# A change to a kernel

A Trainium2 kernel in raw Bass. Each change is traced through the code before it is run; then its result is given, and at the end why.

## The inputs

From the reference program:

~~~python
kernel_name = 'mk_adaln_d1_jaxref_r4_1a3681'
~~~

The reference program's inputs, by name, type and shape:

~~~text
L0_attn_x: float32 [1, 4096, 256]
L0_attn_Wq: float32 [16, 16, 16]
L0_attn_Wp: float32 [256, 256]
L0_attn_bp: float32 [256]
L0_ffn_ln_gamma: float32 [256]
L0_ffn_ln_beta: float32 [256]
L0_ffn_fc1_q: int32 [256, 1024]
L0_ffn_fc1_scales: float32 [2, 1024]
L0_ffn_fc1_bias: float32 [1024]
L0_ffn_fc2_q: int32 [1024, 256]
L0_ffn_fc2_scales: float32 [8, 256]
L0_ffn_fc2_bias: float32 [256]
L0_c: float32 [1, 256]
L0_wmod: float32 [256, 1536]
~~~

## The kernel

This version passes the check below. Parts that the changes do not touch are left out, as marked.

~~~python
import math
from contextlib import ExitStack
import concourse.bass as bass
from concourse import mybir
F32, F16, BF16, I32 = mybir.dt.float32, mybir.dt.float16, mybir.dt.bfloat16, mybir.dt.int32
ALU = mybir.AluOpType
ACT = mybir.ActivationFunctionType
AX = mybir.AxisListType
P = 128
BANK = 512
N, D = 4096, 256
H, E = 16, 16
F = 1024
EPS = 1e-5
TILES = N // P
HALF = N // 2
DC = D // P
FT = F // P
GT = BANK // P
G = N // BANK
E1 = E + 1
KEEP = E - 2
KAPPA_BITS = 13
KAPPA = float(1 << KAPPA_BITS)
REACH = 120.0
Q_HEADS = 4
Q_GROUPS = H // Q_HEADS
GROUPS = G * Q_GROUPS
STEPS = TILES // 2
PAIRS = STEPS * Q_HEADS
S_RING, P_RING, K_RING = 3, 12, 4
K_STEPS = STEPS // 4
K_PAIRS = K_STEPS * Q_HEADS
FILL_K, FILL_Q, FILL_SHIFT = 16 * 8, 16 * 8, 16 * 2
RSQRT_STEPS = 12
SIZES = [3] * 20 + [2] * 2
ENDS = [sum(SIZES[:r + 1]) for r in range(len(SIZES))]
STARTS = [0] + ENDS[:-1]
UNITS = [0, 0] + [2 - r % 2 for r in range(2, len(SIZES))]
WEIGHED = [sum(UNITS[:r + 1]) for r in range(len(SIZES))]
PLACE_ROUND = range(1, len(SIZES), 2)
SLOTS = len(PLACE_ROUND)
LEAD, E_RING = 12, 2
def vector_round(gg, r):
    if gg < Q_GROUPS:
        return r % 3 == 0 and (gg != 1 or r not in (6, 9, 12)) and r < 21
    busy = gg % Q_GROUPS == 0 and 11 <= r <= 18
    return (len(SIZES) * gg + r) % 4 == 0 and not busy
def emission():
    order, by_vector, taken, following = [], [], set(), 0
    for gg in range(GROUPS):
        for r in range(len(SIZES)):
            for i in range(SIZES[r]):
                early = len(order) + LEAD
                if i == 0 and vector_round(gg, r) and early < GROUPS * PAIRS and early not in taken:
                    order.append(early)
                    by_vector.append(True)
                    taken.add(early)
                    continue
                while following in taken:
                    following += 1
                order.append(following)
                by_vector.append(False)
                taken.add(following)
    return order, by_vector
ORDER, BY_VECTOR = emission()
PLACE = {n: e for e, n in enumerate(ORDER)}
TURN = [sum(BY_VECTOR[:e]) if BY_VECTOR[e] else e - sum(BY_VECTOR[:e]) for e in range(len(ORDER))]
SCALAR_PAIRS = [n for n, v in zip(ORDER, BY_VECTOR) if not v]
VECTOR_PAIRS = [n for n, v in zip(ORDER, BY_VECTOR) if v]
def before(pairs, n):
    return sum(m < n for m in pairs)
LEADING = 0.027068335493532315
A1, A0 = -2.201138356860696, 14.14638921401994
B1, B0 = 2.0441128129873114, 2.6635604066484397
FACTOR = 0x40000000 + round((LEADING * 64.0 - 1.0) * 2.0 ** 23)
TURN_ATT, PROJECT, TURN_Z2, UP, DOWN = 0, 2, 9, 11, 28
class Scope:
    def __init__(self, ctx, nc, stage):
        self.nc, self.stage, self.stack = nc, stage, ctx.enter_context(ExitStack())
    def take(self, name, words):
        return self.stack.enter_context(self.nc.sbuf_tensor(f"{self.stage}_{name}", [P, words], F32))[:, :]
    def banks(self, name, n):
        return self.stack.enter_context(self.nc.psum_tensor(f"{self.stage}_{name}", [P, n, BANK], F32))[:, :, :]
    def close(self):
        self.stack.close()
def wait(eng, semaphore, value):
    if value > 0:
        eng.wait_ge(semaphore, value)
def rsqrt(dve, y, v, work, step, n):
    shifted, square = work[:, 0, :], work[:, 1, :]
    v_eps = work[:, 2, :]
    k = n * RSQRT_STEPS
    dve.tensor_scalar(v_eps, v, EPS, None, ALU.add).then_inc(step, 1)
    dve.wait_ge(step, k + 1)
    dve.tensor_scalar(shifted.bitcast(I32), v_eps.bitcast(I32), 1, None, ALU.logical_shift_right).then_inc(step, 1)
    dve.wait_ge(step, k + 2)
    dve.tensor_scalar(y.bitcast(I32), shifted.bitcast(I32), -1.0, float(0x5F3759DF), ALU.mult, ALU.add).then_inc(step, 1)
    for i in range(3):
        dve.wait_ge(step, k + (3 + 3 * i))
        dve.tensor_tensor(square, y, y, ALU.mult).then_inc(step, 1)
        dve.wait_ge(step, k + (4 + 3 * i))
        dve.scalar_tensor_tensor(out=square, in0=square, scalar=-0.5, in1=v_eps, op0=ALU.mult, op1=ALU.mult).then_inc(step, 1)
        dve.wait_ge(step, k + (5 + 3 * i))
        dve.scalar_tensor_tensor(out=y, in0=square, scalar=1.5, in1=y, op0=ALU.add, op1=ALU.mult).then_inc(step, 1)
    dve.wait_ge(step, k + RSQRT_STEPS)
def adaln_layer(nc, x, wq_t, wp_t, bp, gamma, beta, fc1_q, fc1_s, fc1_b, fc2_q, fc2_s, fc2_b,
                c_in, wmod, eye, out):
    ctx = ExitStack()
    def sb(name, shape, dt=F32):
        return ctx.enter_context(nc.sbuf_tensor(name, shape, dt))
    def sem(name):
        return ctx.enter_context(nc.semaphore(name))
    with ctx:
        parts_dram = nc.dram_tensor("parts_dram", [2, D, N], F16, kind="Internal").ap()
        shift_dram = nc.dram_tensor("shift_dram", [2, H, N], F16, kind="Internal").ap()
# ... lines 117 to 120 left out
        w1 = sb("w1", [P, DC, F])
        w2 = sb("w2", [P, FT, D])
        wp = sb("wp", [P, DC, D])
# ... lines 124 to 215 left out
        def first_shifts(eng, half):
            for part in range(2):
                row = 64 * half + 62 + part
                eng.dma_start(asks[row:row + 1, :, :], shift_parts[0:H, part, 0, :]).then_inc(shift0_in, 16)
        def load_asks(eng, c, group):
            heads = slice(group * Q_HEADS, (group + 1) * Q_HEADS)
            of_head = parts_dram[:, heads.start * E:heads.stop * E, c * BANK:(c + 1) * BANK].rearrange("s (h e) n -> s e h n", e=E)
            for b in range(2):
                rows = asks[64 * b:64 * b + 64, heads, :]
                eng.dma_start(rows[0:E], of_head[0]).then_inc(q_in[group], 16)
                eng.dma_start(rows[E:2 * E], of_head[1]).then_inc(q_in[group], 16)
                eng.dma_start(rows[2 * E:3 * E], of_head[0]).then_inc(q_in[group], 16)
                eng.dma_start(rows[3 * E:3 * E + KEEP], of_head[1, 0:KEEP]).then_inc(q_in[group], 16)
        def load_shifts(eng, c, group):
            heads = slice(group * Q_HEADS, (group + 1) * Q_HEADS)
            for b in range(2):
                eng.dma_start(asks[64 * b + 62:64 * b + 64, heads, :],
                              shift_dram[:, heads, c * BANK:(c + 1) * BANK]).then_inc(q_in[group], 16)
        FILL_MAX = 16 * 6
        def load_fall(eng, head, slot):
            rows = bass.ds(head * E, E)
            def put(stack, first, parts, src):
                dst = stack[first * E:(first + parts) * E, bass.ds(slot, 1), :].rearrange("s a n -> s (a n)")
                eng.dma_start(dst, src).then_inc(max_stacks, 16)
            def part(s, times):
                return parts_dram[s:s + 1, rows, :].broadcast_to([times, E, N])
# ... lines 242 to 247 left out
        with nc.Block() as block:
# ... lines 249 to 261 left out
                def stored(g):
                    sp.wait_ge(parts_stored[g % 2], (g // 2 + 1) * 16 * DC)
# ... lines 264 to 295 left out
            def _(pool):
                pool.memset(ones, 1.0).then_inc(c_step, 1)
                pool.memset(values[:, :, :, E:E1], 1.0).then_inc(ones_set, 1)
                pool.wait_ge(ones_set, 1)
# ... lines 300 to 306 left out
                def to_features(g):
                    act.wait_ge(z_turned, g + 1)
                    wait(act, q_tok_mm, g - 1)
                    for k in range(DC):
                        last = act.activation(h_feat[:, g % 2, k, :], ps_turn[:, k, :], ACT.Identity,
                                              bias=mod_col[:, k:k + 1], scale=mod_col[:, 2 + k:3 + k])
                    last.then_inc(h_ready, 1)
# ... lines 314 to 340 left out
            def _(pe):
# ... lines 342 to 348 left out
                pe.wait_ge(const_in, 16)
                def turn(g):
                    pe.wait_ge(z_ready, g + 1)
                    wait(pe, h_ready, g)
                    for k in range(DC):
                        for t in range(GT):
                            last = pe.transpose(ps_turn[:, k, t * P:(t + 1) * P], z_tok[:, g % 2, t, k * P:(k + 1) * P], ident[:, :])
                    last.then_inc(z_turned, 1)
                def norms(g):
                    pe.wait_ge(sq_ready, g + 1)
                    q, b = g % 4, g // 4
                    for k in range(DC):
                        last = pe.matmul(ps_norm[32 * q:32 * q + 32, b, :], by_head[:, k, :], squares[:, k, :],
                                         start=(k == 0), stop=(k == DC - 1))
                    last.then_inc(norm_mm, 1)
# ... lines 364 to 370 left out
                for g in range(G):
# ... lines 372 to 378 left out
                    if g:
                        norms(g - 1)
                    pe.wait_ge(gains_ready, 1) if g == 0 else pe.wait_ge(v_copied, g)
                    for t in range(GT):
                        for k in range(DC):
# ... lines 384 to 433 left out
                def rstd_of(first, last, n):
                    dve.wait_ge(moments_done, last)
                    rsqrt(dve, rstd[:, first * GT:last * GT], moments[:, first * GT:last * GT, 1],
                          rsqrt_work[:, :, 0:(last - first) * GT], rstd_done, n)
                def normalise(g):
                    wait(dve, z_turned, g - 1)
                    for t in range(GT):
                        tile = g * GT + t
                        last = dve.tensor_scalar(z_tok[:, g % 2, t, :], x_in[:, tile, :],
                                                 moments[:, tile, 0:1], rstd[:, tile:tile + 1], ALU.subtract, ALU.mult)
                    last.then_inc(z_ready, 1)
                def split(g):
                    dve.wait_ge(part_hi, g + 1)
                    dve.scalar_tensor_tensor(out=q_parts[:, g % 2, 1, :], in0=ps_qf.rearrange("p k n -> p (k n)"), scalar=double_gain,
                                             in1=q_parts[:, g % 2, 0, :], op0=ALU.mult, op1=ALU.subtract).then_inc(part_lo, 1)
                def half_tops(b):
                    dve.wait_ge(norm_mm, 4 * b + 4)
                    dve.tensor_reduce(half_top[:, b:b + 1], ps_norm[:, b, :], AX.X, ALU.max).then_inc(top_step, 1)
# ... lines 452 to 570 left out
        def tok(name):
            return a.take(name, GT * D).rearrange("p (t d) -> p t d", t=GT)
        att, x1 = tok("att"), tok("x1")
        att_feat = a.take("att_feat", DC * BANK).rearrange("p (k n) -> p k n", k=DC)
        ffn_in = a.take("ffn_in", DC * BANK).rearrange("p (k n) -> p k n", k=DC)
# ... lines 576 to 594 left out
        ps_scores = a.banks("scores", 2 * S_RING)
        ps_sums, ps_out = a.banks("sums", 1)[:, 0, :], a.banks("out", 1)[:, 0, :]
        def held(n):
            turn = TURN[PLACE[n]]
            return exps[turn % E_RING] if BY_VECTOR[PLACE[n]] else probs[turn % P_RING]
        def wide(v):
            return v.unsqueeze(1).broadcast_to([P, GT, D])
        def load_x(eng, o):
            eng.dma_start(x1, x_v[:, o * GT:(o + 1) * GT, :]).then_inc(xn_in, 16)
        def store_y(eng, o, b):
            tiles = slice(o * GT + 2 * b, o * GT + 2 * b + 2)
            eng.dma_start(out_v[:, tiles, :], base[:, 2 * b:2 * b + 2, :]).then_inc(y_stored, 16)
        with nc.Block() as block:
            @block.sync
            def _(sp):
# ... lines 610 to 616 left out
                sp.dma_start(w2_int, fc2_q.rearrange("(k p) f -> p k f", p=P)).then_inc(weights_in, 16)
                sp.dma_start(wp[:, :, :], wp_t.rearrange("(k p) f -> p k f", p=P)).then_inc(weights_in, 16)
                sp.dma_start(w1_scale, fc1_s.partition_broadcast(P)).then_inc(weights_in, 16)
                sp.dma_start(w2_scale, fc2_s.partition_broadcast(P)).then_inc(weights_in, 16)
# ... lines 621 to 651 left out
            def _(act):
                scale = ctx.enter_context(act.register("exp_scale"))
                act.reg_load(scale, exp_scale[0:1, 0:1].bitcast(I32))
                def tanh(o, f):
                    act.wait_ge(half_ready, FT * o + f + 1)
                    wait(act, hidden_ready, FT * o + f - 1)
                    act.activation(half_tanh[:, f % 2, :], half_in[:, f % 2, :], ACT.Tanh).then_inc(tanh_done, 1)
                tanh_after = {}
                for f in range(FT):
                    group, place = divmod(UP + DC * f + DC - 1, SLOTS)
                    over, r = divmod(PLACE_ROUND[place] + 1, len(SIZES))
                    tanh_after[group + over, ENDS[r] - 1] = f
                for gg in range(GROUPS):
                    c, group = divmod(gg, Q_GROUPS)
                    for p in range(PAIRS):
                        e = gg * PAIRS + p
                        if not BY_VECTOR[e]:
                            turn, slot = TURN[e], e % S_RING
                            act.wait_ge(scores_ready, e + 1)
                            if turn >= P_RING:
                                act.wait_ge(steps_done, SCALAR_PAIRS[turn - P_RING] // Q_HEADS + 1)
                            act.activation(probs[turn % P_RING], ps_scores[:, 2 * slot:2 * slot + 2, :], ACT.Exp, scale=scale)\
                               .then_inc(exps_done, 1)
                        if c > 0 and (group, p) in tanh_after:
                            tanh(c - 1, tanh_after[group, p])
                for half in range(2):
                    cols = slice(half * D, (half + 1) * D)
                    act.wait_ge(tail_turned, half + 1)
                    for k in range(DC):
                        act.activation(ffn_in[:, k, cols], ps_scores[:, 4, k * D:(k + 1) * D], ACT.Identity,
                                       bias=beta_col[:, k:k + 1], scale=gamma_col[:, k:k + 1]).then_inc(tail_in, 1)
                    for f in range(FT):
                        act.wait_ge(tail_up, FT * half + f + 1)
                        act.activation(hidden[:, f, cols], ps_scores[:, f % 4, 0:D], ACT.Silu, bias=b1_col[:, f:f + 1]).then_inc(tail_hidden, 1)
            @block.tensor
            def _(pe):
# ... lines 688 to 690 left out
                def scores(e):
                    n = ORDER[e]
                    gg, p = divmod(n, PAIRS)
                    c, group = divmod(gg, Q_GROUPS)
                    j, hq = divmod(p, Q_HEADS)
                    part = n // K_PAIRS
                    if part not in key_parts:
                        key_parts.add(part)
                        pe.wait_ge(k_in[part % K_RING], FILL_K * (part // K_RING + 1))
                    if gg not in ask_groups:
                        ask_groups.add(gg)
                        pe.wait_ge(q_in[group], FILL_Q + (FILL_Q + FILL_SHIFT) * c)
                    if e >= S_RING:
                        pe.wait_ge(taken if BY_VECTOR[e - S_RING] else exps_done, TURN[e - S_RING] + 1)
                    for b in range(2):
                        rows, col = slice(64 * b, 64 * b + 64), (j % K_STEPS) * P
                        last = pe.matmul(ps_scores[:, 2 * (e % S_RING) + b, :], keys[rows, part % K_RING, hq, col:col + P],
                                         asks[rows, group * Q_HEADS + hq, :], start=True, stop=True)
                    last.then_inc(scores_ready, 1)
                def weigh(gg, unit):
                    j, b = divmod(unit, 2)
                    if unit == 0:
                        pe.wait_ge(sums_cleared, 1) if gg == 0 else pe.wait_ge(group_done, gg)
                    if b == 0:
                        pe.wait_ge(exps_done, before(SCALAR_PAIRS, gg * PAIRS + Q_HEADS * (j + 1)))
                        wait(pe, vector_exps, before(VECTOR_PAIRS, gg * PAIRS + Q_HEADS * (j + 1)))
                    for hq in range(Q_HEADS):
                        n = gg * PAIRS + Q_HEADS * j + hq
                        last = pe.matmul(ps_sums[32 * hq:32 * hq + E1, :], values[:, j + STEPS * b, (gg % Q_GROUPS) * Q_HEADS + hq, :],
                                         held(n)[:, b, :], start=(unit == 0), stop=(unit == 2 * STEPS - 1))
                    if b == 1:
                        last.then_inc(steps_done, 1)
                def by_columns(to, held, moved, start, stop):
                    for q in range(4):
                        last = pe.matmul(to[32 * q:32 * q + 32, :], held[:, 32 * q:32 * q + 32], moved, start=start, stop=stop)
                    return last
                def turn(bank, source):
                    for t in range(GT):
                        for q in range(4):
                            last = pe.matmul(bank[32 * q:32 * q + 32, t * P:(t + 1) * P],
                                             source(t)[:, 32 * q:32 * q + 32], ident[:, :], start=True, stop=True)
                    return last
                def turn_sums(gg):
                    pe.wait_ge(sums_copied, gg + 1)
                    turn(ps_sums, lambda t: sums_sb[:, t * P:(t + 1) * P]).then_inc(sums_turned, 1)
                def turn_att(o, k, bank):
                    turn(bank, lambda t: att[:, t, k * P:(k + 1) * P]).then_inc(att_turned, 1)
                def project(t, to):
                    for k in range(DC):
                        last = by_columns(to, att_feat[:, k, t * P:(t + 1) * P], wp[:, k, :], k == 0, k == DC - 1)
                    last.then_inc(proj_mm, 1)
                def turn_z2(k, bank):
                    turn(bank, lambda t: z2[:, t, k * P:(k + 1) * P]).then_inc(z2_turned, 1)
                def up(f, k, bank):
                    last = by_columns(bank, w1[:, k, f * P:(f + 1) * P], ffn_in[:, k, :], k == 0, k == DC - 1)
                    if k == DC - 1:
                        last.then_inc(up_mm, 1)
                def down(t, f, to):
                    last = by_columns(to, hidden[:, f, t * P:(t + 1) * P], w2[:, f, :], f == 0, f == FT - 1)
                    if f == FT - 1:
                        last.then_inc(down_mm, 1)
                def out_piece(o, s):
                    if TURN_ATT <= s < TURN_ATT + DC:
                        k = s - TURN_ATT
                        if k == 0:
                            wait(pe, y_ready, 2 * o)
                            pe.wait_ge(group_done, Q_GROUPS * o + 2)
                        else:
                            pe.wait_ge(af_ready, 2 * o + 1)
                            pe.wait_ge(group_done, Q_GROUPS * o + 4)
                        turn_att(o, k, ps_out)
                    elif PROJECT <= s < PROJECT + GT:
                        t = s - PROJECT
                        if t == 0:
                            pe.wait_ge(w_step, 4)
                            pe.wait_ge(af_ready, 2 * o + 2)
                        elif t == 2:
                            pe.wait_ge(x1_ready, 2 * o + 1)
                        project(t, ps_out[:, (t % 2) * D:(t % 2 + 1) * D])
                    elif TURN_Z2 <= s < TURN_Z2 + DC:
                        k = s - TURN_Z2
                        pe.wait_ge(z2_ready, o + 1) if k == 0 else pe.wait_ge(fi_ready, 2 * o + 1)
                        turn_z2(k, ps_out)
                    elif UP <= s < UP + DC * FT:
                        f, k = divmod(s - UP, DC)
                        if s == UP:
                            pe.wait_ge(w_step, 6 + FT)
                            pe.wait_ge(fi_ready, 2 * o + 2)
                        elif k == 0:
                            pe.wait_ge(half_ready, FT * o + f)
                        up(f, k, ps_out)
                    elif DOWN <= s < DOWN + GT * FT // 2:
                        t, pair = divmod(s - DOWN, FT // 2)
                        if s == DOWN:
                            pe.wait_ge(half_ready, FT * o + FT)
                        if t == 0:
                            pe.wait_ge(hidden_ready, FT * o + 2 * pair + 2)
                        elif t == 2 and pair == 0:
                            pe.wait_ge(y_ready, 2 * o + 1)
                        for f in (2 * pair, 2 * pair + 1):
                            down(t, f, ps_out[:, (t % 2) * D:(t % 2 + 1) * D])
                for gg in range(GROUPS):
                    c, group = divmod(gg, Q_GROUPS)
                    for r in range(len(SIZES)):
                        for p in range(STARTS[r], ENDS[r]):
                            scores(gg * PAIRS + p)
                        if r == 0 and gg > 0:
                            for unit in range(WEIGHED[-1], 2 * STEPS):
                                weigh(gg - 1, unit)
                        if r == 1 and gg > 0:
                            turn_sums(gg - 1)
                        for unit in range(WEIGHED[r] - UNITS[r], WEIGHED[r]):
                            weigh(gg, unit)
                        if r in PLACE_ROUND and c > 0:
                            out_piece(c - 1, group * SLOTS + r // 2)
                for unit in range(WEIGHED[-1], 2 * STEPS):
                    weigh(GROUPS - 1, unit)
                turn_sums(GROUPS - 1)
                o = G - 1
                pe.wait_ge(group_done, GROUPS)
                for k in range(DC):
                    turn_att(o, k, ps_scores[:, k, :])
                for t in range(GT):
                    if t == 0:
                        pe.wait_ge(af_ready, 2 * o + 2)
                    project(t, [ps_scores[:, 2, :], ps_out][t // 2][:, (t % 2) * D:(t % 2 + 1) * D])
                for half in range(2):
                    cols = slice(half * D, (half + 1) * D)
                    pe.wait_ge(z2_ready, o + half + 1)
                    wait(pe, tail_in, DC * half)
                    for k in range(DC):
                        for t in range(2):
                            last = by_columns(ps_scores[:, 4, k * D + t * P:k * D + (t + 1) * P],
                                              att[:, 2 * half + t, k * P:(k + 1) * P], ident[:, :], True, True)
                    last.then_inc(tail_turned, 1)
                    pe.wait_ge(tail_in, DC * (half + 1))
                    for f in range(FT):
                        wait(pe, tail_hidden, FT * half + f - 3)
                        for k in range(DC):
                            last = by_columns(ps_scores[:, f % 4, 0:D], w1[:, k, f * P:(f + 1) * P], ffn_in[:, k, cols],
                                              k == 0, k == DC - 1)
                        last.then_inc(tail_up, 1)
# ... lines 833 to 841 left out
            def _(dve):
                def copy_sums(gg):
                    dve.wait_ge(steps_done, STEPS * (gg + 1))
                    dve.tensor_copy(sums_sb, ps_sums).then_inc(sums_copied, 1)
                def divide(gg):
                    c, group = divmod(gg, Q_GROUPS)
                    turned = ps_sums.rearrange("p (t h e) -> p t h e", t=GT, h=Q_HEADS)
                    dve.wait_ge(sums_turned, gg + 1)
                    dve.reciprocal(inverse, turned[:, :, :, E]).then_inc(inverse_ready, 1)
                    dve.wait_ge(inverse_ready, gg + 1)
                    if c > 0 and group == 0:
                        dve.wait_ge(att_turned, 2 * c)
                    cols = slice(group * Q_HEADS * E, (group + 1) * Q_HEADS * E)
                    dve.tensor_tensor(att[:, :, cols].rearrange("p t (h e) -> p t h e", h=Q_HEADS), turned[:, :, :, 0:E],
                                      inverse.unsqueeze(3).broadcast_to([P, GT, Q_HEADS, E]), ALU.mult).then_inc(group_done, 1)
                def take_att(o, k, bank):
                    dve.wait_ge(att_turned, 2 * o + k + 1)
                    dve.tensor_copy(att_feat[:, k, :], bank).then_inc(af_ready, 1)
                def residual(o, b, bank):
                    dve.wait_ge(proj_mm, GT * o + 2 * b + 2)
                    if b == 0:
                        dve.wait_ge(xb_ready, o + 1)
                    dve.tensor_tensor(x1[:, 2 * b:2 * b + 2, :], bank.rearrange("p (t d) -> p t d", d=D),
                                      x1[:, 2 * b:2 * b + 2, :], ALU.add).then_inc(x1_ready, 1)
# ... lines 866 to 875 left out
                def first_norm(o):
                    dve.wait_ge(x1_ready, 2 * o + 2)
                    stats_of(x1, 0, 2 * o)
                    wait(dve, z2_turned, 2 * o)
                    for t in range(GT):
                        last = dve.tensor_scalar(z1[:, t, :], x1[:, t, :], mo2[:, 0, t, 0:1], rs2[:, 0, t:t + 1], ALU.subtract, ALU.mult)
                    last.then_inc(z1_ready, 1)
                def second_norm(o):
# ... lines 884 to 894 left out
                    for t in range(GT):
                        last = dve.tensor_scalar(z2[:, t, :], hid[:, t, :], mo2[:, 1, t, 0:1], rs2[:, 1, t:t + 1], ALU.subtract, ALU.mult)
                    last.then_inc(z2_ready, 1)
                def add_bias(o):
                    dve.wait_ge(xn_in, 16 * (o + 1))
                    dve.tensor_tensor(x1, x1, wide(bp_ga[:, :]), ALU.add).then_inc(xb_ready, 1)
                def finish_base(o):
                    dve.wait_ge(base_step, 3 * o + 1)
                    dve.tensor_tensor(base, base, wide(b2_gb[:, :]), ALU.add).then_inc(base_step, 1)
                    dve.wait_ge(base_step, 3 * o + 2)
                    dve.tensor_tensor(base, base, x1, ALU.add).then_inc(base_step, 1)
                def exp_step(d, i):
                    e = PLACE[VECTOR_PAIRS[d]]
                    slot, values_out = e % S_RING, exps[d % E_RING].rearrange("p b n -> p (b n)")
                    power_f = power.bitcast(F32)
                    if i == 0:
                        dve.wait_ge(scores_ready, e + 1)
                        wait(dve, exp_scaled, d)
                        if d == 0:
                            dve.wait_ge(scale_set, 1)
                        dve.tensor_scalar(power, ps_scores[:, 2 * slot:2 * slot + 2, :].rearrange("p b n -> p (b n)"),
                                          log2_scale, -120.0 * 2.0 ** 23, ALU.mult, ALU.max).then_inc(taken, 1)
                    elif i == 1:
                        dve.wait_ge(taken, d + 1)
                        wait(dve, vector_exps, d)
                        dve.tensor_scalar(fraction.bitcast(I32), power, 0x007FFFFF, 0x3E800000,
                                          ALU.bitwise_and, ALU.bitwise_or).then_inc(power_step, 1)
                    elif i == 2:
                        dve.wait_ge(power_step, 4 * d + 1)
                        dve.tensor_scalar(power, power, 0x7F800000, FACTOR,
                                          ALU.bitwise_and, ALU.bitwise_xor).then_inc(power_step, 1)
                    elif i == 3:
                        dve.wait_ge(power_step, 4 * d + 2)
                        if d >= E_RING:
                            dve.wait_ge(steps_done, VECTOR_PAIRS[d - E_RING] // Q_HEADS + 1)
                        dve.scalar_tensor_tensor(out=values_out, in0=fraction, scalar=A1 * 2.0 ** -2, in1=fraction,
                                                 op0=ALU.add, op1=ALU.mult).then_inc(power_step, 1)
                    elif i == 4:
                        dve.wait_ge(power_step, 4 * d + 3)
                        dve.scalar_tensor_tensor(out=fraction, in0=fraction, scalar=B1 * 2.0 ** -2, in1=fraction,
                                                 op0=ALU.add, op1=ALU.mult).then_inc(power_step, 1)
                    elif i == 5:
                        dve.wait_ge(power_step, 4 * d + 4)
                        dve.scalar_tensor_tensor(out=fraction, in0=fraction, scalar=B0 * 2.0 ** -4, in1=power_f,
                                                 op0=ALU.add, op1=ALU.mult).then_inc(exp_scaled, 1)
                    elif i == 6:
                        dve.wait_ge(exp_scaled, d + 1)
                        dve.scalar_tensor_tensor(out=values_out, in0=values_out, scalar=A0 * 2.0 ** -4, in1=fraction,
                                                 op0=ALU.add, op1=ALU.mult).then_inc(vector_exps, 1)
                def take_z2(o, k, bank):
                    dve.wait_ge(z2_turned, 2 * o + k + 1)
                    dve.tensor_scalar(ffn_in[:, k, :], bank, gamma_col[:, k:k + 1], beta_col[:, k:k + 1],
                                      ALU.mult, ALU.add).then_inc(fi_ready, 1)
                def take_up(o, f):
                    dve.wait_ge(up_mm, FT * o + f + 1)
                    dve.tensor_scalar(half_in[:, f % 2, :], ps_out, b1_col[:, f:f + 1], 0.5, ALU.add, ALU.mult).then_inc(half_ready, 1)
                def finish_hidden(o, f):
                    dve.wait_ge(tanh_done, FT * o + f + 1)
                    dve.scalar_tensor_tensor(out=hidden[:, f, :], in0=half_tanh[:, f % 2, :], scalar=1.0, in1=half_in[:, f % 2, :],
                                             op0=ALU.add, op1=ALU.mult).then_inc(hidden_ready, 1)
                def finish_y(o, b, bank):
                    dve.wait_ge(down_mm, GT * o + 2 * b + 2)
                    dve.wait_ge(base_step, 3 * o + 3)
                    dve.tensor_tensor(base[:, 2 * b:2 * b + 2, :], bank.rearrange("p (t d) -> p t d", d=D),
                                      base[:, 2 * b:2 * b + 2, :], ALU.add).then_inc(y_ready, 1)
                def after_piece(o, s):
                    if TURN_ATT <= s < TURN_ATT + DC:
                        take_att(o, s - TURN_ATT, ps_out)
                    elif s in (PROJECT + 1, PROJECT + 3):
                        b = (s - PROJECT) // 2
                        residual(o, b, ps_out)
                        if b == 1:
                            first_norm(o)
                            second_norm(o)
                    elif TURN_Z2 <= s < TURN_Z2 + DC:
                        take_z2(o, s - TURN_Z2, ps_out)
                    elif UP <= s < UP + DC * FT and (s - UP) % DC == DC - 1:
                        take_up(o, (s - UP) // DC)
                    elif s in (DOWN + FT - 1, DOWN + 2 * FT - 1):
                        finish_y(o, (s - DOWN) // FT, ps_out)
                def after_tanh(o, s):
                    if UP <= s < UP + DC * FT and (s - UP) % DC == DC - 1:
                        finish_hidden(o, (s - UP) // DC)
# ... lines 978 to 991 left out
                def weights():
                    dve.wait_ge(weights_in, 160)
                    dve.tensor_tensor(bp_ga[:, :], bp_ga[:, :], mod[:, 0, :], ALU.mult).then_inc(w_step, 1)
                    dve.tensor_tensor(b2_gb[:, :], b2_gb[:, :], sign[:, 0, :], ALU.mult).then_inc(w_step, 1)
                    for k in range(DC):
                        dve.tensor_tensor(wp[:, k, :], wp[:, k, :], mod[:, 0, :], ALU.mult).then_inc(w_step, 1)
                    dve.scalar_tensor_tensor(out=w1[:, :, :], in0=w1_int, scalar=-128.0, in1=w1_scale,
                                             op0=ALU.add, op1=ALU.mult).then_inc(w_step, 1)
                    dve.scalar_tensor_tensor(out=w2[:, :, :], in0=w2_int, scalar=-128.0, in1=w2_scale,
                                             op0=ALU.add, op1=ALU.mult).then_inc(w_step, 1)
                def gate_weights():
                    dve.wait_ge(w_step, 6)
                    for k in range(FT):
                        dve.tensor_tensor(w2[:, k, :], w2[:, k, :], sign[:, 0, :], ALU.mult).then_inc(w_step, 1)
                    dve.wait_ge(w_step, 6 + FT)
                exps_begun, exps_at = 0, {}
                for gg in range(GROUPS):
                    c, group = divmod(gg, Q_GROUPS)
                    for r in range(len(SIZES)):
                        now = len(SIZES) * gg + r
                        if r % 2 == 0 and c > 0 and (r > 0 or group > 0):
                            after_piece(c - 1, group * SLOTS + r // 2 - 1)
                        if BY_VECTOR[gg * PAIRS + STARTS[r]]:
                            exps_at[now] = exps_begun
                            exps_begun += 1
                            for i in (0, 1, 2):
                                exp_step(exps_at[now], i)
                        if r == 0 and gg > 0:
                            copy_sums(gg - 1)
                        if r == 1 and gg > 0:
                            divide(gg - 1)
                        if now - 1 in exps_at:
                            for i in (3, 4):
                                exp_step(exps_at[now - 1], i)
                        if now - 2 in exps_at:
                            for i in (5, 6):
                                exp_step(exps_at[now - 2], i)
                        if r % 2 == 1 and c > 0:
                            s = group * SLOTS + r // 2 - 1
                            if s > 0:
                                after_tanh(c - 1, s)
                        if (gg, r) == (1, 8):
                            weights()
                        if (gg, r) == (1, 12):
                            gate_weights()
                        if (group, r) == (0, 4) and c > 0:
                            add_bias(c - 1)
                        if (group, r) == (2, 9) and c > 0:
                            finish_base(c - 1)
                    if group == Q_GROUPS - 1 and c > 0:
                        after_piece(c - 1, Q_GROUPS * SLOTS - 1)
                add_bias(G - 1)
                copy_sums(GROUPS - 1)
                divide(GROUPS - 1)
                o = G - 1
                for k in range(DC):
                    take_att(o, k, ps_scores[:, k, :])
                def wide2(v):
                    return v.unsqueeze(1).broadcast_to([P, 2, D])
                def stats_of_half(src, half, r):
                    n = 2 * o + 2 * half + r
                    tiles = range(2 * half, 2 * half + 2)
                    for t in tiles:
                        last = dve.bn_stats(st2[:, t, :], src[:, t, :])
                    last.then_inc(n_stats, 1)
# ... lines 1057 to 1062 left out
                    rsqrt(dve, rs2[:, r, pair], mo2[:, r, pair, 1], rsqrt_work2[:, :, pair], n_rstd, n)
                def scaled_half(to, src, half, r):
                    for t in range(2 * half, 2 * half + 2):
                        last = dve.tensor_scalar(to[:, t, :], src[:, t, :], mo2[:, r, t, 0:1], rs2[:, r, t:t + 1], ALU.subtract, ALU.mult)
                    return last
                dve.wait_ge(z2_turned, 2 * o)
                dve.wait_ge(base_step, 3 * o)
                for half in range(2):
# ... lines 1071 to 1075 left out
                    dve.wait_ge(z1_ready, o + half + 1)
                    dve.tensor_tensor(hid[:, pair, :], z1[:, pair, :], wide2(mod[:, 2, :]), ALU.mult).then_inc(scaled, 1)
                    dve.wait_ge(scaled, o + half + 1)
                    dve.tensor_tensor(hid[:, pair, :], hid[:, pair, :], wide2(mod[:, 1, :]), ALU.add).then_inc(hid_ready, 1)
                    dve.wait_ge(hid_ready, o + half + 1)
                    stats_of_half(hid, half, 1)
                    scaled_half(att, hid, half, 1).then_inc(z2_ready, 1)
                dve.wait_ge(y_stored, 32 * o)
                for half in range(2):
                    pair = slice(2 * half, 2 * half + 2)
                    dve.tensor_tensor(base[:, pair, :], hid[:, pair, :], wide2(mod[:, 3, :]), ALU.mult).then_inc(tail_base, 1)
                    dve.wait_ge(tail_base, 3 * half + 1)
                    dve.tensor_tensor(base[:, pair, :], base[:, pair, :], wide2(b2_gb[:, :]), ALU.add).then_inc(tail_base, 1)
                    dve.wait_ge(tail_base, 3 * half + 2)
                    dve.tensor_tensor(base[:, pair, :], base[:, pair, :], x1[:, pair, :], ALU.add).then_inc(tail_base, 1)
                    dve.wait_ge(tail_base, 3 * half + 3)
                    dve.wait_ge(tail_down, half + 1)
                    dve.tensor_tensor(base[:, pair, :], [ps_scores[:, 5, :], ps_out][half].rearrange("p (t d) -> p t d", d=D),
                                      base[:, pair, :], ALU.add).then_inc(y_ready, 1)
_INS = ['L0_attn_x', 'L0_attn_Wq', 'L0_attn_Wp', 'L0_attn_bp', 'L0_ffn_ln_gamma', 'L0_ffn_ln_beta', 'L0_ffn_fc1_q',
        'L0_ffn_fc1_scales', 'L0_ffn_fc1_bias', 'L0_ffn_fc2_q', 'L0_ffn_fc2_scales', 'L0_ffn_fc2_bias', 'L0_c', 'L0_wmod']
def kernel(**inputs):
# ... lines 1098 to 1107 left out
    args = [nc.dram_tensor(name, a.shape, mybir.dt.from_np(a.dtype), kind="ExternalInput").ap() for name, a in arrays.items()]
    out = nc.dram_tensor("out", (1, N, D), F32, kind="ExternalOutput").ap()
# ... lines 1110 to 1113 left out
~~~

## The check

Each version is built for the chip and then run in the instruction-level simulator with its race detector on. The run must end, and the outputs must be finite and agree with the reference within bounds. A version can fail by a data race, a semaphore race, a deadlock, NaN or inf, wrong values, a read of memory that it has not written, or a refusal by the build. The simulator fills memory that was never written with NaN and refuses most reads of bytes that still belong to an earlier tile. The race detector takes semaphore waits and drains, with what follows from them, as order. Queue order serves between TensorE's matmuls and transposes, except in the row-tile case below; on another engine it does not order a compute instruction's write after an earlier compute instruction's read, whatever the distance. It also counts as data races, when nothing orders them, two engines on one PSUM bank and 32-partition quadrant, reads included; two matmuls from different row tiles of one tiling mode into one bank and quadrant; and two Pool instructions in which different Q7 cores both read or both write the same 16 partitions, the cores being counted from each operand's start partition. A wait on an engine's compute instruction covers its earlier compute instructions. Most reads of SBUF or PSUM bytes last written under another tensor's name are refused, padding included.

## Change 1, to the kernel above

~~~diff
--- before.py
+++ after.py
@@ -33,24 +33,24 @@
 K_PAIRS = K_STEPS * Q_HEADS
 FILL_K, FILL_Q, FILL_SHIFT = 16 * 8, 16 * 8, 16 * 2
 RSQRT_STEPS = 12
-SIZES = [3] * 20 + [2] * 2
-ENDS = [sum(SIZES[:r + 1]) for r in range(len(SIZES))]
-STARTS = [0] + ENDS[:-1]
-UNITS = [0, 0] + [2 - r % 2 for r in range(2, len(SIZES))]
-WEIGHED = [sum(UNITS[:r + 1]) for r in range(len(SIZES))]
-PLACE_ROUND = range(1, len(SIZES), 2)
+ROUND = 2
+ROUNDS = PAIRS // ROUND
+LATE = 2
+UNITS = [0] * 4 + [2 if r in (9, 21) else 1 for r in range(4, ROUNDS)]
+WEIGHED = [sum(UNITS[:r + 1]) for r in range(ROUNDS)]
+PLACE_ROUND = [r for r in range(2, ROUNDS) if r % 4 != 1][:22]
 SLOTS = len(PLACE_ROUND)
 LEAD, E_RING = 12, 2
 def vector_round(gg, r):
     if gg < Q_GROUPS:
-        return r % 3 == 0 and (gg != 1 or r not in (6, 9, 12)) and r < 21
-    busy = gg % Q_GROUPS == 0 and 11 <= r <= 18
-    return (len(SIZES) * gg + r) % 4 == 0 and not busy
+        return (ROUNDS * gg + r) % 5 == 0 and (gg != 1 or r < 15)
+    busy = gg % Q_GROUPS == 0 and 15 <= r <= 28
+    return (ROUNDS * gg + r) % 7 == 0 and not busy
 def emission():
     order, by_vector, taken, following = [], [], set(), 0
     for gg in range(GROUPS):
-        for r in range(len(SIZES)):
-            for i in range(SIZES[r]):
+        for r in range(ROUNDS):
+            for i in range(ROUND):
                 early = len(order) + LEAD
                 if i == 0 and vector_round(gg, r) and early < GROUPS * PAIRS and early not in taken:
                     order.append(early)
@@ -74,7 +74,7 @@
 A1, A0 = -2.201138356860696, 14.14638921401994
 B1, B0 = 2.0441128129873114, 2.6635604066484397
 FACTOR = 0x40000000 + round((LEADING * 64.0 - 1.0) * 2.0 ** 23)
-TURN_ATT, PROJECT, TURN_Z2, UP, DOWN = 0, 2, 9, 11, 28
+TURN_ATT, PROJECT, TURN_Z2, UP, DOWN = 0, 2, 10, 12, 28
 class Scope:
     def __init__(self, ctx, nc, stage):
         self.nc, self.stage, self.stack = nc, stage, ctx.enter_context(ExitStack())
@@ -658,9 +658,8 @@
                     act.activation(half_tanh[:, f % 2, :], half_in[:, f % 2, :], ACT.Tanh).then_inc(tanh_done, 1)
                 tanh_after = {}
                 for f in range(FT):
-                    group, place = divmod(UP + DC * f + DC - 1, SLOTS)
-                    over, r = divmod(PLACE_ROUND[place] + 1, len(SIZES))
-                    tanh_after[group + over, ENDS[r] - 1] = f
+                    group, place = divmod(2 * (UP + DC * f + DC - 1) + 1, SLOTS)
+                    tanh_after[group, ROUND * (PLACE_ROUND[place] + 2) - 1] = f
                 for gg in range(GROUPS):
                     c, group = divmod(gg, Q_GROUPS)
                     for p in range(PAIRS):
@@ -724,8 +723,8 @@
                     for q in range(4):
                         last = pe.matmul(to[32 * q:32 * q + 32, :], held[:, 32 * q:32 * q + 32], moved, start=start, stop=stop)
                     return last
-                def turn(bank, source):
-                    for t in range(GT):
+                def turn(bank, source, tiles=range(GT)):
+                    for t in tiles:
                         for q in range(4):
                             last = pe.matmul(bank[32 * q:32 * q + 32, t * P:(t + 1) * P],
                                              source(t)[:, 32 * q:32 * q + 32], ident[:, :], start=True, stop=True)
@@ -733,87 +732,93 @@
                 def turn_sums(gg):
                     pe.wait_ge(sums_copied, gg + 1)
                     turn(ps_sums, lambda t: sums_sb[:, t * P:(t + 1) * P]).then_inc(sums_turned, 1)
-                def turn_att(o, k, bank):
-                    turn(bank, lambda t: att[:, t, k * P:(k + 1) * P]).then_inc(att_turned, 1)
-                def project(t, to):
-                    for k in range(DC):
-                        last = by_columns(to, att_feat[:, k, t * P:(t + 1) * P], wp[:, k, :], k == 0, k == DC - 1)
-                    last.then_inc(proj_mm, 1)
-                def turn_z2(k, bank):
-                    turn(bank, lambda t: z2[:, t, k * P:(k + 1) * P]).then_inc(z2_turned, 1)
-                def up(f, k, bank):
-                    last = by_columns(bank, w1[:, k, f * P:(f + 1) * P], ffn_in[:, k, :], k == 0, k == DC - 1)
+                def turn_att(k, bank, tiles=range(GT)):
+                    last = turn(bank, lambda t: att[:, t, k * P:(k + 1) * P], tiles)
+                    if GT - 1 in tiles:
+                        last.then_inc(att_turned, 1)
+                def project(t, k, to):
+                    last = by_columns(to, att_feat[:, k, t * P:(t + 1) * P], wp[:, k, :], k == 0, k == DC - 1)
                     if k == DC - 1:
+                        last.then_inc(proj_mm, 1)
+                def turn_z2(k, bank, tiles):
+                    last = turn(bank, lambda t: z2[:, t, k * P:(k + 1) * P], tiles)
+                    if GT - 1 in tiles:
+                        last.then_inc(z2_turned, 1)
+                def up(f, k, half, bank):
+                    cols = slice(half * D, (half + 1) * D)
+                    last = by_columns(bank[:, cols], w1[:, k, f * P:(f + 1) * P], ffn_in[:, k, cols], k == 0, k == DC - 1)
+                    if k == DC - 1 and half == 1:
                         last.then_inc(up_mm, 1)
                 def down(t, f, to):
                     last = by_columns(to, hidden[:, f, t * P:(t + 1) * P], w2[:, f, :], f == 0, f == FT - 1)
                     if f == FT - 1:
                         last.then_inc(down_mm, 1)
-                def out_piece(o, s):
+                def out_half(o, h):
+                    s, half = divmod(h, 2)
                     if TURN_ATT <= s < TURN_ATT + DC:
                         k = s - TURN_ATT
-                        if k == 0:
+                        if h == 0:
                             wait(pe, y_ready, 2 * o)
                             pe.wait_ge(group_done, Q_GROUPS * o + 2)
-                        else:
+                        elif half == 0:
                             pe.wait_ge(af_ready, 2 * o + 1)
                             pe.wait_ge(group_done, Q_GROUPS * o + 4)
-                        turn_att(o, k, ps_out)
+                        turn_att(k, ps_out, range(2 * half, 2 * half + 2))
                     elif PROJECT <= s < PROJECT + GT:
                         t = s - PROJECT
-                        if t == 0:
+                        if half == 0 and t == 0:
                             pe.wait_ge(w_step, 4)
                             pe.wait_ge(af_ready, 2 * o + 2)
-                        elif t == 2:
+                        elif half == 0 and t == 2:
                             pe.wait_ge(x1_ready, 2 * o + 1)
-                        project(t, ps_out[:, (t % 2) * D:(t % 2 + 1) * D])
+                        project(t, half, ps_out[:, (t % 2) * D:(t % 2 + 1) * D])
                     elif TURN_Z2 <= s < TURN_Z2 + DC:
                         k = s - TURN_Z2
-                        pe.wait_ge(z2_ready, o + 1) if k == 0 else pe.wait_ge(fi_ready, 2 * o + 1)
-                        turn_z2(k, ps_out)
+                        if half == 0:
+                            pe.wait_ge(z2_ready, o + 1) if k == 0 else pe.wait_ge(fi_ready, 2 * o + 1)
+                        turn_z2(k, ps_out, range(2 * half, 2 * half + 2))
                     elif UP <= s < UP + DC * FT:
-                        f, k = divmod(s - UP, DC)
-                        if s == UP:
+                        f, step = divmod(h - 2 * UP, 2 * DC)
+                        if h == 2 * UP:
                             pe.wait_ge(w_step, 6 + FT)
                             pe.wait_ge(fi_ready, 2 * o + 2)
-                        elif k == 0:
+                        elif step == 0:
                             pe.wait_ge(half_ready, FT * o + f)
-                        up(f, k, ps_out)
+                        up(f, step % DC, step // DC, ps_out)
                     elif DOWN <= s < DOWN + GT * FT // 2:
-                        t, pair = divmod(s - DOWN, FT // 2)
-                        if s == DOWN:
+                        t, f = divmod(h - 2 * DOWN, FT)
+                        if h == 2 * DOWN:
                             pe.wait_ge(half_ready, FT * o + FT)
                         if t == 0:
-                            pe.wait_ge(hidden_ready, FT * o + 2 * pair + 2)
-                        elif t == 2 and pair == 0:
+                            pe.wait_ge(hidden_ready, FT * o + f + 1)
+                        elif t == 2 and f == 0:
                             pe.wait_ge(y_ready, 2 * o + 1)
-                        for f in (2 * pair, 2 * pair + 1):
-                            down(t, f, ps_out[:, (t % 2) * D:(t % 2 + 1) * D])
+                        down(t, f, ps_out[:, (t % 2) * D:(t % 2 + 1) * D])
                 for gg in range(GROUPS):
                     c, group = divmod(gg, Q_GROUPS)
-                    for r in range(len(SIZES)):
-                        for p in range(STARTS[r], ENDS[r]):
+                    for r in range(ROUNDS):
+                        for p in range(ROUND * r, ROUND * r + ROUND):
                             scores(gg * PAIRS + p)
-                        if r == 0 and gg > 0:
-                            for unit in range(WEIGHED[-1], 2 * STEPS):
-                                weigh(gg - 1, unit)
-                        if r == 1 and gg > 0:
-                            turn_sums(gg - 1)
+                        if r < LATE and gg > 0:
+                            weigh(gg - 1, WEIGHED[-1] + r)
                         for unit in range(WEIGHED[r] - UNITS[r], WEIGHED[r]):
                             weigh(gg, unit)
                         if r in PLACE_ROUND and c > 0:
-                            out_piece(c - 1, group * SLOTS + r // 2)
+                            out_half(c - 1, group * SLOTS + PLACE_ROUND.index(r))
+                        if r == LATE and gg > 0:
+                            turn_sums(gg - 1)
                 for unit in range(WEIGHED[-1], 2 * STEPS):
                     weigh(GROUPS - 1, unit)
                 turn_sums(GROUPS - 1)
                 o = G - 1
                 pe.wait_ge(group_done, GROUPS)
                 for k in range(DC):
-                    turn_att(o, k, ps_scores[:, k, :])
+                    turn_att(k, ps_scores[:, k, :])
                 for t in range(GT):
                     if t == 0:
                         pe.wait_ge(af_ready, 2 * o + 2)
-                    project(t, [ps_scores[:, 2, :], ps_out][t // 2][:, (t % 2) * D:(t % 2 + 1) * D])
+                    for k in range(DC):
+                        project(t, k, [ps_scores[:, 2, :], ps_out][t // 2][:, (t % 2) * D:(t % 2 + 1) * D])
                 for half in range(2):
                     cols = slice(half * D, (half + 1) * D)
                     pe.wait_ge(z2_ready, o + half + 1)
@@ -903,7 +908,7 @@
                     dve.tensor_tensor(base, base, wide(b2_gb[:, :]), ALU.add).then_inc(base_step, 1)
                     dve.wait_ge(base_step, 3 * o + 2)
                     dve.tensor_tensor(base, base, x1, ALU.add).then_inc(base_step, 1)
-                def exp_step(d, i):
+                def exp_of(d, i):
                     e = PLACE[VECTOR_PAIRS[d]]
                     slot, values_out = e % S_RING, exps[d % E_RING].rearrange("p b n -> p (b n)")
                     power_f = power.bitcast(F32)
@@ -1004,42 +1009,45 @@
                     for k in range(FT):
                         dve.tensor_tensor(w2[:, k, :], w2[:, k, :], sign[:, 0, :], ALU.mult).then_inc(w_step, 1)
                     dve.wait_ge(w_step, 6 + FT)
-                exps_begun, exps_at = 0, {}
+                begun, begun_at = 0, {}
                 for gg in range(GROUPS):
                     c, group = divmod(gg, Q_GROUPS)
-                    for r in range(len(SIZES)):
-                        now = len(SIZES) * gg + r
-                        if r % 2 == 0 and c > 0 and (r > 0 or group > 0):
-                            after_piece(c - 1, group * SLOTS + r // 2 - 1)
-                        if BY_VECTOR[gg * PAIRS + STARTS[r]]:
-                            exps_at[now] = exps_begun
-                            exps_begun += 1
-                            for i in (0, 1, 2):
-                                exp_step(exps_at[now], i)
-                        if r == 0 and gg > 0:
+                    for r in range(ROUNDS):
+                        now = ROUNDS * gg + r
+                        if r - 1 in PLACE_ROUND and c > 0:
+                            h = group * SLOTS + PLACE_ROUND.index(r - 1)
+                            if h % 2 == 1:
+                                after_piece(c - 1, h // 2)
+                        if BY_VECTOR[ROUND * now]:
+                            begun_at[now] = begun
+                            begun += 1
+                            for i in (0, 1):
+                                exp_of(begun_at[now], i)
+                        if r == LATE and gg > 0:
                             copy_sums(gg - 1)
-                        if r == 1 and gg > 0:
+                        if r == LATE + 1 and gg > 0:
                             divide(gg - 1)
-                        if now - 1 in exps_at:
-                            for i in (3, 4):
-                                exp_step(exps_at[now - 1], i)
-                        if now - 2 in exps_at:
-                            for i in (5, 6):
-                                exp_step(exps_at[now - 2], i)
-                        if r % 2 == 1 and c > 0:
-                            s = group * SLOTS + r // 2 - 1
-                            if s > 0:
-                                after_tanh(c - 1, s)
-                        if (gg, r) == (1, 8):
+                        for ago, steps in ((1, (2, 3)), (2, (4, 5)), (3, (6,))):
+                            if now - ago in begun_at:
+                                for i in steps:
+                                    exp_of(begun_at[now - ago], i)
+                        if r - 3 in PLACE_ROUND and c > 0:
+                            h = group * SLOTS + PLACE_ROUND.index(r - 3)
+                            if h % 2 == 1:
+                                after_tanh(c - 1, h // 2)
+                        if (gg, r) == (1, 18):
                             weights()
-                        if (gg, r) == (1, 12):
+                        if (gg, r) == (1, 24):
                             gate_weights()
-                        if (group, r) == (0, 4) and c > 0:
+                        if (group, r) == (0, 5) and c > 0:
                             add_bias(c - 1)
-                        if (group, r) == (2, 9) and c > 0:
+                        if (group, r) == (2, 13) and c > 0:
                             finish_base(c - 1)
-                    if group == Q_GROUPS - 1 and c > 0:
-                        after_piece(c - 1, Q_GROUPS * SLOTS - 1)
+                    for r in range(ROUNDS, ROUNDS + 3):
+                        if r - 3 in PLACE_ROUND and c > 0:
+                            h = group * SLOTS + PLACE_ROUND.index(r - 3)
+                            if h % 2 == 1:
+                                after_tanh(c - 1, h // 2)
                 add_bias(G - 1)
                 copy_sums(GROUPS - 1)
                 divide(GROUPS - 1)
~~~

### Trace

1. The hunks, in order.
 - Constants: 22 rounds of 3 or 2 pairs become `ROUNDS = 32` rounds of 2. `UNITS`, `WEIGHED`, `PLACE_ROUND`, `SLOTS`, `vector_round` and `emission` follow.
 - Pieces: `TURN_Z2` 9→10, `UP` 11→12.
 - ScalarE: `tanh_after` keys.
 - TensorE: `turn`, `turn_att`, `project`, `turn_z2`, `up` are cut in halves. `out_half` (bank `ps_out`; `att_turned`, `proj_mm`, `z2_turned`, `up_mm`, `down_mm`) replaces `out_piece`. Late weighs go at r=0,1 and `turn_sums` after the half at r=2. The tail calls are adapted.
 - VectorE: `exp_step` becomes `exp_of` with stages (0,1), (2,3), (4,5), (6). `after_piece`, `after_tanh`, `copy_sums`, `divide`, `weights`, `gate_weights`, `add_bias` and `finish_base` move.

2. Constants. `UNITS` sums to 28+2=30, so `WEIGHED[-1]`=30, and `weigh(gg - 1, WEIGHED[-1] + r)` gives units 30 and 31: all 32. `PLACE_ROUND` is 2,3,4,6,7,8,…,26,27,28,30, so `SLOTS`=22, four groups give 88 halves, and that is 44 pieces. DOWN+16=44. UP+16=28=DOWN. PAIRS = 2·32, so `BY_VECTOR[ROUND * now]` indexes the first emission of a round. All agree.

3. Are a unit's exps all emitted before TensorE waits for them? The tightest case is r≥22, where the unit is r-2. At r=22, unit 20 needs pairs below 44. Emissions so far are 46. Vector pairs run 12 ahead, at least 5 rounds apart, so at most two are outstanding, leaving 44 contiguous pairs. At r=0 of the next group, unit 30 needs 64, with 66-2=64. This suffices exactly. A vector pair below 2r began before round r-6, and its stage 6 is at +3, so `vector_exps` is met.

4. Can the 12-slot `probs` ring stall? The exp of emission 2r+1 reuses a slot of pair ≤2r-11. At r=8 that is pair 5, needing 4 units, and `WEIGHED[7]`=4. At r=6 it is pair 1, needing 2 units, and `WEIGHED[5]`=2. At r=31 it is pair 51, needing 26, and 29 are done. No cycle.

5. Can the two-slot `exps` ring stall? Stage 3 of d sits at VectorE round R+1 and waits for pair 2R-8. For R=4 that is pair 0, 2 units, met by TensorE at the end of round 5 (`WEIGHED[5]`=2). TensorE's round 5 waits only for emissions 7 and 8 and for `group_done` taken at r=4. `divide` is at VectorE r=3, earlier in its program. R=2 needs 32 old units, done at r=1. From gg=4 the spacing is at least 7. It closes. The weigh of a round also comes before that round's half, so that half's wait cannot hold it back.

6. Stages of one exp. Stage 2 overwrites `power` after `power_step, 4 * d + 1`; stage 4 overwrites `fraction` after 4d+3; stage 5 waits 4d+4; stage 6 waits `exp_scaled`. The next d begins at least 5 rounds later, after stage 6 was issued at +3, and waits `exp_scaled, d` and `vector_exps, d`. The last vector round is 1015 (early pair 2042); its stage 6 is at 1018, inside the loop.

7. Group boundary. Unit 31 is at r=1. `copy_sums` at r=2 waits 16·gg steps, `turn_sums` at r=2 waits for the copy, `divide` at r=3 waits for the turn, and unit 0 at r=4 waits `group_done, gg`. The half at r=2 now precedes `turn_sums`. Its waits for the four groups are: h=0 `y_ready, 2 * o` and `group_done, Q_GROUPS * o + 2`; h=22 `fi_ready, 2 * o + 1`; h=44 `half_ready, FT * o + 5`; h=66 none. Each producer was issued by VectorE at r=31 or earlier. No cycle.

8. `ps_out` between TensorE writes and VectorE reads. Parity holds across groups because 22 is even. An odd half at round ρ is taken first thing at ρ+1, and the next even half is at ρ+1 or later. Each new overwrite has its wait: h=2 `af_ready, 2 * o + 1`; h=4 `af_ready, 2 * o + 2`; h=8 `x1_ready`; h=20 `z2_ready`; h=22 `fi_ready`; h=24 `fi_ready, 2 * o + 2`; each `step == 0` `half_ready`; h=56 `half_ready, FT * o + FT`; h=72 `y_ready`. An odd half is written before its piece's completion semaphore. No bank conflict is open.

9. Accumulation after splitting `up`. Steps run k=0,1 on columns 0:256, then k=0,1 on 256:512. The second `start=True` clears the bank's has-written bits but not data, as the Trainium skill's PSUM page states. The first group has finished by then, so nothing is lost. `project` and `down` likewise finish a column half before starting the other. Turns are single matmuls. The row tiling is the same full 128 rows.

10. Does any semaphore count slip? `att_turned` and `z2_turned` rise only if `GT - 1 in tiles`, once per k. `proj_mm` rises at k=1, `up_mm` at k=1 of half 1. The tail calls `turn_att` with all four tiles and `project` for both k. Counts hold. `finish_y` fires at s=35 (h=71: t=1, f=7) and s=43 (h=87, r=30, taken at r=31).

11. `tanh_after`: 27+4f gives (1,5),(1,9),(1,13),(1,17),(1,21),(2,3),(2,7),(2,11). The pairs are 19, 31, 41, 51, 63, 15, 25, 35, all below 64. Each is at the end of round place+1, while `take_up` is first in that round. `finish_hidden` is at place+3. For place round 30 the loop `range(ROUNDS, ROUNDS + 3)` reaches r=33 and issues it before the next group. ScalarE's f=4 tanh needs emission 63, `half_ready` and `hidden_ready` f-1, so that wait is met.

12. Is `half_in[f % 2]` overwritten while an earlier VectorE read is open? Queue order does not serve there. `take_up(f)` waits `up_mm` f+1, and `up(f)` had waited `half_ready` f, which is `take_up(f-1)`. That instruction is issued at least 5 rounds after `take_up(f-2)`, while `finish_hidden(f-2)` comes 2 rounds after it. So the wait covers the read. `finish_hidden` itself waited for the tanh read. `half_tanh` is guarded by `hidden_ready` f-1.

13. `hidden` reads: h=56+f waits `hidden_ready, FT * o + f + 1`. The last `finish_hidden` is at group 2 r=19, while h=63 is at r=27. `att`: h=0 needs groups 0,1, h=2 needs all four, and `divide` of group 0 waits `att_turned, 2 * c`.

14. Moved blocks. `add_bias` at r=5 precedes residual (h=7, round 11, taken at 12). `finish_base` at (2,13) precedes `finish_y` in group 3. `weights` at (1,18) and `gate_weights` at (1,24) precede use in gg=4, and TensorE keeps `w_step` 4 and 6+FT. `first_norm` at r=17 comes before h=20 at r=28. The loader that fills `x1` and the asks, and `second_norm`, are partly left out; nothing printed conflicts with the new positions.

15. Tail. `group_done, GROUPS` comes after `finish_y` of the previous chunk in VectorE's program, so `ps_out` is free for `project` t=2,3. The final weighs have waited for all exps, so the score banks are free.

16. Weighing. The riskiest new access is `take_up` rewriting `half_in` under the shifted `after_tanh`; it is closed by `pe.wait_ge(half_ready, FT * o + f)` together with `up_mm`. The thinnest scheduling margin is the exact count of 44 pairs at r=22, which holds. What remains is the left-out loader queue. The forecast is a pass.

Verdict before the run: it passes the check (chance of passing: 88 in 100).

### Result

The version passed the check. It also gave the right result on a Trainium2 chip.

## Why change 1 passed

A near version deadlocked:

~~~text
DeadlockException: Deadlock detected!
simulate(): machine quiescent with 41 timeline(s) still parked — deadlock:
  core 0 I-1211: parked on SemWait { wait: SyncWait { sync_type: semaphore, id: 175, ant_name: Some("scores_ready"), wait_mode: sem_ge_imm, wait_value: Some(81), wait_reg: None }, receive_overhead_ns: 0 }
  core 0 I-23710: parked on SemWait { wait: SyncWait { sync_type: semaphore, id: 179, ant_name: Some("exp_scaled"), wait_mode: sem_ge_imm, wait_value: Some(7), wait_reg: None }, receive_overhead_ns: 7 }
[cut]
~~~

From that version to this one:

~~~diff
--- before.py
+++ after.py
@@ -44,5 +44,5 @@
 def vector_round(gg, r):
     if gg < Q_GROUPS:
-        return r % 5 == 0 and (gg != 1 or r < 15)
+        return (ROUNDS * gg + r) % 5 == 0 and (gg != 1 or r < 15)
     busy = gg % Q_GROUPS == 0 and 15 <= r <= 28
     return (ROUNDS * gg + r) % 7 == 0 and not busy
@@ -779,11 +779,11 @@
                         turn_z2(k, ps_out, range(2 * half, 2 * half + 2))
                     elif UP <= s < UP + DC * FT:
-                        f, k = divmod(s - UP, DC)
+                        f, step = divmod(h - 2 * UP, 2 * DC)
                         if h == 2 * UP:
                             pe.wait_ge(w_step, 6 + FT)
                             pe.wait_ge(fi_ready, 2 * o + 2)
-                        elif k == 0 and half == 0:
+                        elif step == 0:
                             pe.wait_ge(half_ready, FT * o + f)
-                        up(f, k, half, ps_out)
+                        up(f, step % DC, step // DC, ps_out)
                     elif DOWN <= s < DOWN + GT * FT // 2:
                         t, f = divmod(h - 2 * DOWN, FT)
~~~

The easiest place to break is the hand-over between two VectorE exps that share `power` and `fraction`. `exp_of(d, 0)` waits for `exp_scaled` to reach d. Stage 5 of the previous exp, which makes that increment, is issued two rounds after its start, and in a round the new start comes first. That wait alone needs two starts at least three rounds apart. `exp_of(d, 1)`, issued in the same round, also waits for `vector_exps` to reach d, and stage 6 makes that increment three rounds after its start, again behind the new start. Two starts must therefore lie at least four rounds apart. `(ROUNDS * gg + r) % 5 == 0` counts rounds across groups, so starts are at least 5 apart.

The near version had `r % 5 == 0`. Its first group starts seven exps, at r = 0 to 30. The eighth, d = 7, starts at r = 0 of the next group, two rounds after r = 30. It waits for `exp_scaled` 7, while stage 5 of d = 6 stands behind it on VectorE. The message shows that wait. The `scores_ready` 81 wait is likely the sync engine's key loader: `scores(67)` waits for `taken` from emission 64.

On the chip the near `up` would also give wrong values (not run: the deadlock comes first). It ran k = 0 for both column halves before k = 1. By the PSUM page, the second half's `start=True` clears the whole bank's bits in that quadrant, so k = 1 overwrites the first half. `up(f, step % DC, step // DC, ps_out)` finishes one half first.

The deadlock rule comes from the code and the message.

The trace in hindsight. The forecast was right. Step 6 decided it: the next d begins "at least 5 rounds later", after stage 6 at +3. It asserts the spacing without testing a group boundary. Recounted, the starts at rounds 30 and 35 are 5 apart, and 125 and 133 are 8 apart. Step 9 closes the other near fault, with both k finished before the second `start=True`. Step 16 ranks `half_in` as riskiest; the near run points to the exp spacing instead. Step 14 leaves the loaders and `second_norm` open because their lines are left out, and the result settles these for the simulator; the chip run gave the right result too.

To carry over. When a staged software pipeline is spread over more rounds, count the smallest gap between starts across the group boundary, and compare it with the round in which the stage that releases the shared buffer is issued. When an accumulation is split by columns within one PSUM bank, finish each column group before the next `start=True` in that bank and quadrant.
